# A change to a kernel

A Trainium2 kernel in raw Bass. Each change is traced through the code before it is run; then its result is given, and at the end why.

## The inputs

From the reference program:

~~~python
kernel_name = 'mk_conv_preact_d1_conv_nchw256_r4_664ca6'
_drawn_inputs = setup_inputs
def setup_inputs(seed: int=0):
    np.random.seed(seed)
    _w = jnp.asarray
    def _rec_inputs():
        import jax
        import jax.numpy as jnp
        _gk = jax.random.key(seed)
        x = -0.0003929 + 0.9999 * jax.random.normal(jax.random.fold_in(_gk, 1), (16, 64, 16, 16), jnp.float32)
        return x
    x = _rec_inputs()
    def _L0_conv_setup():
        import jax, jax.numpy as jnp
        import numpy as np
        HEADS = 8
        DIM_HEAD = 16
        DIM = 64
        HIDDEN = HEADS * DIM_HEAD
        EPS = 1e-05
        def group_norm(x, w, b, groups, eps=EPS):
            B, C, H, W = x.shape
            xg = x.reshape(B, groups, C // groups, H, W)
            mu = xg.mean(axis=(2, 3, 4), keepdims=True)
            var = xg.var(axis=(2, 3, 4), keepdims=True)
            xg = (xg - mu) * jax.lax.rsqrt(var + eps)
            x = xg.reshape(B, C, H, W)
            return x * w[None, :, None, None] + b[None, :, None, None]
        key = jax.random.key(seed)
        ks = jax.random.split(key, 4)
        B, H, W = (16, 16, 16)
        x = jax.random.normal(ks[0], (B, DIM, H, W), dtype=jnp.float32)
        qkv_w = jax.random.normal(ks[1], (3 * HIDDEN, DIM), dtype=jnp.float32) * 0.02
        qkv_b = jnp.zeros((3 * HIDDEN,), dtype=jnp.float32)
        out_w = jax.random.normal(ks[2], (DIM, HIDDEN), dtype=jnp.float32) * 0.02
        out_b = jnp.zeros((DIM,), dtype=jnp.float32)
        gn1_w = jnp.ones((DIM,), dtype=jnp.float32)
        gn1_b = jnp.zeros((DIM,), dtype=jnp.float32)
        gn2_w = jnp.ones((DIM,), dtype=jnp.float32)
        gn2_b = jnp.zeros((DIM,), dtype=jnp.float32)
        return {'x': x, 'gn1_w': gn1_w, 'gn1_b': gn1_b, 'qkv_w': qkv_w, 'qkv_b': qkv_b, 'out_w': out_w, 'out_b': out_b, 'gn2_w': gn2_w, 'gn2_b': gn2_b}
    _L0_conv_all = _L0_conv_setup()
    _L0_conv_in = {k: v for k, v in _L0_conv_all.items() if k in ('gn1_w', 'gn1_b', 'qkv_w', 'qkv_b', 'out_w', 'out_b', 'gn2_w', 'gn2_b')}
    del _L0_conv_all
    return {'x': x, 'L0_conv_gn1_w': _L0_conv_in['gn1_w'], 'L0_conv_gn1_b': _L0_conv_in['gn1_b'], 'L0_conv_qkv_w': _L0_conv_in['qkv_w'], 'L0_conv_qkv_b': _L0_conv_in['qkv_b'], 'L0_conv_out_w': _L0_conv_in['out_w'], 'L0_conv_out_b': _L0_conv_in['out_b'], 'L0_conv_gn2_w': _L0_conv_in['gn2_w'], 'L0_conv_gn2_b': _L0_conv_in['gn2_b']}
def setup_inputs(seed=0):
    import zlib
    import numpy as np
    out = dict(_drawn_inputs(seed))
    spreads = {'L0_conv_gn1_w': (1.0, 0.6),
     'L0_conv_gn1_b': (0.0, 0.507),
     'L0_conv_qkv_b': (0.0, 0.1),
     'L0_conv_out_b': (0.0, 0.1),
     'L0_conv_gn2_w': (1.0, 0.2),
     'L0_conv_gn2_b': (0.0, 0.1)}
    factors = {'L0_conv_qkv_w': 3.233}
    for name, (base, spread) in spreads.items():
        noise = np.random.default_rng([zlib.crc32(name.encode()), seed]).standard_normal(out[name].shape)
        drawn = base * np.exp(spread * noise) if base else spread * noise
        out[name] = jnp.asarray(drawn.astype(out[name].dtype))
    for name, factor in factors.items():
        out[name] = (out[name] * factor).astype(out[name].dtype)
    return out
~~~

## The kernel

This version passes the check below. Parts that the changes do not touch are left out, as marked.

~~~python
import numpy as np
import concourse.bass as bass
import concourse.mybir as mybir
from contextlib import ExitStack
F32 = mybir.dt.float32
F32R = mybir.dt.float32r
ALU = mybir.AluOpType
ACT = mybir.ActivationFunctionType
AX = mybir.AxisListType
IMAGES, CHANNELS, SIDE = 16, 64, 16
PIX = SIDE * SIDE
HEADS, DIM = 8, 16
HIDDEN = HEADS * DIM
PAIRS = IMAGES // 2
P = 2 * CHANNELS
CHUNKS = PIX // 128
BLOCKS = 2 * CHUNKS
GROUPS = 32
# ... lines 19 to 26 stand in the diff
def attention_kernel(nc, x, params, weights, b_qkv, matrices, out):
    ctx = ExitStack()
    with ctx:
        def sb(name, shape, dt=F32):
            return ctx.enter_context(nc.sbuf_tensor(name, shape, dt))
        def sem(name):
            return ctx.enter_context(nc.semaphore(name))
        x_sb = sb("x_sb", [P, PAIRS, PIX])
        par_avg = sb("par_avg", [P, PARAMS + P])
        par, avg_group = par_avg[:, 0:PARAMS], par_avg[:, PARAMS:PARAMS + P]
        mats = sb("mats", [P, MATRICES, P])
        w_all = sb("w_all", [P, 3 * HIDDEN + CHANNELS])
# ... lines 39 to 47 stand in the diff
        dev2 = sb("dev2", [P, PAIRS])
        gvar = sb("gvar", [P, PAIRS])
        pow_in = sb("pow_in", [P, PAIRS, 2])
# ... lines 51 to 58 left out
        xn = sb("xn", [P, 2, PIX])
        split = sb("split", [P, 2, 2, PIX], F32R)
        xt = sb("xt", [P, 2, 2, PIX], F32R)
        kmx = sb("kmx", [128, BLOCKS * HEADS])
        ek = sb("ek", [128, 2, BLOCKS * HIDDEN])
# ... lines 64 to 66 left out
        ks = sb("ks", [128, 2, BLOCKS * HEADS])
# ... lines 68 to 81 left out
        obc = sb("obc", [P, 1])
# ... lines 83 to 87 left out
        def bank(name, shape):
            return ctx.enter_context(nc.psum_tensor(name, shape, F32))
        kv_ps = [bank(f"kv_ps{u}", [128, BLOCKS, 2, HEADS, DIM]) for u in range(2)]
        q_ps = bank("q_ps", [128, 2, PIX])
        c_ps = bank("c_ps", [128, 512])
        o_ps = [bank(f"o_ps{u}", [128, 512]) for u in range(2)]
# ... lines 94 to 100 stand in the diff
        w_step = sem("w_step")
        w_ready = sem("w_ready")
        b_step = sem("b_step")
        b_ready = sem("b_ready")
        obc_done, obc_ready = sem("obc_done"), sem("obc_ready")
        xstat_ready, xmv_ready, gavg_done = sem("xstat_ready"), sem("xmv_ready"), sem("gavg_done")
# ... lines 107 to 115 stand in the diff
        qmax_ready, qexp_ready, rq_ready = sem("qmax_ready"), sem("qexp_ready"), sem("rq_ready")
        ctx_done, ctxm_ready, fold_done, fold_ready = (
            sem("ctx_done"), sem("ctxm_ready"), sem("fold_done"), sem("fold_ready"))
        out_done, ostat_ready, omv_ready = sem("out_done"), sem("ostat_ready"), sem("omv_ready")
        cen_done, cdev_ready, msq_ready = sem("cen_done"), sem("cdev_ready"), sem("msq_ready")
        var_done, ve_ready, gn2_step, gn2_ready = (
            sem("var_done"), sem("ve_ready"), sem("gn2_step"), sem("gn2_ready"))
        tm_ready = sem("tm_ready")
        tt_ready, res_ready = sem("tt_ready"), sem("res_ready")
        stored = [sem(f"stored{u}") for u in range(2)]
        def at(j, u, lag):
            return 2 * j + u + lag, (u + lag) % 2, j + (u + lag) // 2
        def rows(image):
# ... lines 129 to 134 stand in the diff
        def run_pipeline(eng, step, first, steady, last):
            a, b = steady if LOOPS else (last + 1, last + 1)
            for i in range(first, a):
                step(i // 2, i % 2)
            if b > a:
                with eng.Fori(a // 2, b // 2) as j:
                    for i in (a, a + 1):
# ... lines 142 to 147 stand in the diff
        @block.sync
# ... lines 149 to 167 stand in the diff
                sp.dma_start(o_pair[p], res[:, r, :]).then_inc(stored[r], DMA)
# ... lines 169 to 196 stand in the diff
                    minus_half[:, 2 * a:2 * b].rearrange("p (a t) -> p a t", t=2),
# ... lines 198 to 211 stand in the diff
                e = ek[:, r, :].rearrange("p (g d) -> p g d", d=DIM)
                nc.gpsimd.tensor_tensor(tree[:], e[:, :, 0:8], e[:, :, 8:16], ALU.add).then_inc(tree_step, 1)
                pool.wait_ge(tree_step, 3 * p + 1)
                nc.gpsimd.tensor_tensor(tree2[:], tree[:, :, 0:4], tree[:, :, 4:8],
                                        ALU.add).then_inc(tree_step, 1)
                pool.wait_ge(tree_step, 3 * p + 2)
                wait(pool, ksum_ready, p)
                nc.gpsimd.tensor_tensor(tree3[:], tree2[:, :, 0:2], tree2[:, :, 2:4],
                                        ALU.add).then_inc(tree_step, 1)
                pool.wait_ge(tree_step, 3 * p + 3)
                wait(pool, rks_ready, p - 1)
# ... lines 223 to 229 stand in the diff
                wait(pool, tm_ready, p + 1)
                wait(pool, tt_ready, p - 1)
# ... lines 232 to 234 left out
                nc.gpsimd.tensor_tensor(coef_q[:, r:r + 1], orstd[:, r:r + 1], par[:, GN2_W:GN2_W + 1],
                                        ALU.mult).then_inc(gn2_step, 1)
                pool.wait_ge(gn2_step, 2 * p + 2)
# ... lines 238 to 282 stand in the diff
                    return
                wait(act, ksub_ready, p + 1)
                nc.scalar.activation(ek[:, r, :], ek[:, r, :], ACT.Exp).then_inc(kexp_ready, 1)
            def query_exp(j, u):
                p, r, h = at(j, u, 0)
                if not there(p):
                    return
                wait(act, qmax_ready, p + 1)
                wait(act, out_done, p - 1)
                wait(act, rq_ready, p - 1)
                for image in range(2):
                    last = nc.scalar.activation(eq[:, r, image, :], q_ps[:, image, :], ACT.Exp,
                                                bias=nqmax[:, r, image:image + 1],
# ... lines 296 to 302 stand in the diff
                wait(act, rq_ready, p + 1)
                wait(act, out_done, p - 1)
                for image in range(2):
                    last = nc.scalar.activation(fold[:, r, image, :],
                                                fold_ps[:, image * CHANNELS:(image + 1) * CHANNELS],
# ... lines 308 to 314 stand in the diff
                wait(act, res_ready, p - 1)
# ... lines 316 to 349 stand in the diff
                        nc.tensor.matmul(kv_ps[r][:, image * CHUNKS + chunk, :, :, :], ones[:, 0:128],
                                         bsplit[:, HIDDEN:3 * HIDDEN], start=(chunk == 0), stop=False,
                                         skip_group_check=True)
                    for chunk in range(CHUNKS):
                        pixels = xt[:, r, image, chunk * 128:(chunk + 1) * 128]
                        for w in (w_hi, w_lo):
                            ins = nc.tensor.matmul(kv_ps[r][:, image * CHUNKS + chunk, :, :, :], pixels,
                                                   w[:, HIDDEN:3 * HIDDEN], start=False,
                                                   stop=(chunk == CHUNKS - 1 and w is w_lo),
# ... lines 359 to 368 stand in the diff
                                 skip_group_check=True)
                for w in (w_hi, w_lo):
                    ins = nc.tensor.matmul(q_ps[:, :, :], w[:, 0:HIDDEN], xt[:, r, :, :], start=False,
                                           stop=(w is w_lo), skip_group_check=True)
                ins.then_inc(q_done, 1)
            def context(j, u):
# ... lines 375 to 379 left out
                for blk in range(BLOCKS):
                    image, chunk = divmod(blk, CHUNKS)
                    cols = slice(blk * HIDDEN, (blk + 1) * HIDDEN)
                    ins = nc.tensor.matmul(ctx_ps[:, image * HIDDEN:(image + 1) * HIDDEN],
                                           vs[:, r, cols], ek[:, r, cols],
# ... lines 385 to 391 stand in the diff
                for image in range(2):
                    ins = nc.tensor.matmul(fold_ps[:, image * CHANNELS:(image + 1) * CHANNELS],
                                           ctxm[:, image, :], wo_sb[:], start=False, stop=True,
                                           skip_group_check=True)
                ins.then_inc(fold_done, 1)
            def outputs(j, u):
                p, r, h = at(j, u, -2)
                if not there(p):
                    return
                wait(pe, fold_ready, p + 1)
                wait(pe, tt_ready, p - 1)
                for image in range(2):
                    ins = nc.tensor.matmul(o_ps[r][image * CHANNELS:(image + 1) * CHANNELS, 0:PIX],
# ... lines 405 to 411 stand in the diff
                nc.tensor.matmul(o_ps[r][:, MEAN:MEAN + 1], mats[:, CENTER, :], omv[:, r, 0:1],
                                 start=True, stop=True).then_inc(cen_done, 1)
            def variance(j, u):
                p, r, h = at(j, u, -3)
                if not there(p):
                    return
                wait(pe, msq_ready, p + 1)
# ... lines 419 to 459 stand in the diff
                                        ALU.subtract).then_inc(gn_step, 1)
                dve.wait_ge(gn_step, s + 1)
                nc.vector.tensor_tensor(dev2[:, a:b], dev[:, a:b], dev[:, a:b], ALU.mult).then_inc(gn_step, 1)
                dve.wait_ge(gn_step, s + 2)
                nc.vector.tensor_tensor(gvar[:, a:b], dev2[:, a:b], avg[:, :, 1], ALU.add).then_inc(gn_step, 1)
                dve.wait_ge(gn_step, s + 3)
# ... lines 466 to 474 stand in the diff
                nc.vector.tensor_scalar(coef_a[:, a:b], rstd[:, a:b, 1], par[:, GN1_W:GN1_W + 1], None,
                                        ALU.mult).then_inc(gn_step, 1)
                nc.vector.tensor_scalar(coef_p[:, a:b], rstd[:, a:b, 0], 1.0, None, ALU.add)
                nc.vector.tensor_tensor(mean_r[:, a:b], rstd[:, a:b, 0], avg[:, :, 0],
                                        ALU.mult).then_inc(gn_step, 1)
                dve.wait_ge(gn_step, s + 5)
                nc.vector.tensor_tensor(mean_a[:, a:b], coef_a[:, a:b], avg[:, :, 0],
                                        ALU.mult).then_inc(gn_step, 1)
# ... lines 483 to 485 left out
                nc.vector.tensor_scalar(coef_b[:, a:b], mean_a[:, a:b], -1.0, par[:, GN1_B:GN1_B + 1],
                                        ALU.mult, ALU.add).then_inc(coef_ready, 1)
            def prepare_weights():
# ... lines 489 to 497 stand in the diff
                return kv_ps[r][:, :, 1, :, :]
            def per_head(t):
                return t.rearrange("p (b g d) -> p b g d", b=BLOCKS, g=HEADS)
# ... lines 501 to 503 left out
            def key_max(j, u):
                p, r, h = at(j, u, 0)
                if not there(p):
                    return
                wait(dve, kv_done, p + 1)
                wait(dve, ksub_ready, p)
                nc.vector.tensor_reduce(kmx[:], keys_of(r), AX.X, ALU.max).then_inc(kmax_ready, 1)
            def key_shift(j, u):
                p, r, h = at(j, u, 0)
                if not there(p):
                    return
                wait(dve, kmax_ready, p + 1)
                wait(dve, ctx_done, p - 1)
                nc.vector.tensor_tensor(per_head(ek[:, r, :]), keys_of(r), spread(kmx[:]),
                                        ALU.subtract).then_inc(ksub_ready, 1)
            def query_max(j, u):
                p, r, h = at(j, u, 0)
                if not there(p):
                    return
                wait(dve, q_done, p + 1)
                nc.vector.tensor_reduce(nqmax[:, r, :], q_ps[:, :, :], AX.X, ALU.max,
                                        negate=True).then_inc(qmax_ready, 1)
            def key_norm(j, u):
                p, r, h = at(j, u, -1)
                if not there(p):
                    return
# ... lines 530 to 535 stand in the diff
                    return
                wait(dve, rks_ready, p + 1)
                wait(dve, ctx_done, p - 1)
# ... lines 539 to 545 stand in the diff
                wait(dve, fold_ready, p - 1)
                nc.vector.reciprocal(rq[:, r, :], qs[:, r, :]).then_inc(rq_ready, 1)
                wait(dve, ctx_done, p + 1)
                wait(dve, fold_done, p)
                nc.vector.tensor_tensor(ctxm[:], ctx_ps.rearrange("p (i d) -> p i d", i=2),
# ... lines 551 to 570 stand in the diff
            def deviation(j, u):
                p, r, h = at(j, u, -3)
                if not there(p):
                    return
                wait(dve, obc_ready, 1)
                wait(dve, cen_done, p + 1)
                nc.vector.tensor_tensor(cdev[:, r:r + 1], o_ps[r][:, MEAN:MEAN + 1], obc[:],
                                        ALU.add).then_inc(cdev_ready, 1)
            def squared_deviation(j, u):
                p, r, h = at(j, u, -3)
                if not there(p):
                    return
                wait(dve, cdev_ready, p + 1)
                nc.vector.scalar_tensor_tensor(out=msq[:, r:r + 1], in0=cdev[:, r:r + 1],
                                               scalar=cdev[:, r:r + 1], in1=omv[:, r, 1:2],
                                               op0=ALU.mult, op1=ALU.add).then_inc(msq_ready, 1)
# ... lines 587 to 599 stand in the diff
                wait(dve, stored[r], DMA * h)
                nc.vector.scalar_tensor_tensor(out=res[:, r, :], in0=x_sb[:, p, :], scalar=of(coef_p, p),
                                               in1=tt[:, r, :], op0=ALU.mult,
# ... lines 603 to 634 stand in the diff
    arr = {k: np.ascontiguousarray(v) for k, v in inputs.items()}
# ... lines 636 to 639 left out
    image = (c[:, None] // CHANNELS == c[None, :] // CHANNELS) / CHANNELS
    heads = c[:, None] // DIM == c[None, :] // DIM
    matrices = np.stack([np.eye(P) - image, image, heads], axis=1).astype(np.float32)
    data = {
# ... lines 644 to 650 stand in the diff
    args = [nc.dram_tensor(n + "_dram", a.shape, mybir.dt.from_np(a.dtype), kind="ExternalInput").ap()
# ... lines 652 to 656 left out
~~~

## The check

Each version is built for the chip and then run in the instruction-level simulator with its race detector on. The run must end, and the outputs must be finite and agree with the reference within bounds. A version can fail by a data race, a semaphore race, a deadlock, NaN or inf, wrong values, a read of memory that it has not written, or a refusal by the build. The simulator fills memory that was never written with NaN and refuses most reads of bytes that still belong to an earlier tile.

## Change 1, to the kernel above

~~~diff
--- before.py
+++ after.py
@@ -19,8 +19,8 @@
 GROUP_CH = CHANNELS // GROUPS
 EPS = 1e-5
 QSCALE = DIM ** -0.5
-FIRST = 2
-LOADS = ((0, 2), (2, 5), (5, 8))
+GROUPED = ((0, 1), (1, 3), (3, 5), (5, 8))
+DIRECT = 2
 DMA = 16
 GN1_W, GN1_B, OUT_B, GN2_W, GN2_B, PARAMS = range(6)
 CENTER, AVG_IMAGE, HEAD_MASK, MATRICES = range(4)
@@ -39,9 +39,9 @@
         w_f, wo_sb = w_all[:, 0:3 * HIDDEN], w_all[:, 3 * HIDDEN:]
         w_hi = sb("w_hi", [P, 3 * HIDDEN], F32R)
         w_lo = sb("w_lo", [P, 3 * HIDDEN], F32R)
-        brow = sb("brow", [64, 3 * HIDDEN])
-        bsplit = sb("bsplit", [64, 3 * HIDDEN], F32R)
-        ones = sb("ones", [64, 512], F32R)
+        brow = sb("brow", [P, 3 * HIDDEN])
+        bsplit = sb("bsplit", [P, 3 * HIDDEN], F32R)
+        ones = sb("ones", [P, 512], F32R)
         xstat = sb("xstat", [P, PAIRS, 6])
         xmv = sb("xmv", [P, PAIRS, 2])
         dev = sb("dev", [P, PAIRS])
@@ -94,7 +94,8 @@
         MEAN, VAR = PIX, PIX + 1
         ctx_ps = c_ps[:, 0:2 * HIDDEN]
         fold_ps = c_ps[:, 2 * HIDDEN:2 * HIDDEN + 2 * CHANNELS]
-        x_in = [sem(f"x_in{n}") for n in range(len(LOADS))]
+        gavg_banks = (o_ps[0], o_ps[1]) * 2
+        x_in = [sem(f"x_in{n}") for n in range(len(GROUPED))]
         par_in, mats_in, w_in, b_in = (sem(n) for n in ("par_in", "mats_in", "w_in", "b_in"))
         b_zero = sem("b_zero")
         ones_ready = sem("ones_ready")
@@ -107,9 +108,8 @@
         gn_step, pow_ready, rstd_ready = sem("gn_step"), sem("pow_ready"), sem("rstd_ready")
         coef_ready = sem("coef_ready")
         xn_ready, hi_ready, lo_ready = sem("xn_ready"), sem("hi_ready"), sem("lo_ready")
-        xt_high = sem("xt_high")
         xt_in = [sem(f"xt_in{u}") for u in range(2)]
-        kv_done, q_done = sem("kv_done"), sem("q_done")
+        image1_done, kv_done, q_done = sem("image1_done"), sem("kv_done"), sem("q_done")
         kmax_ready, ksub_ready, kexp_ready = sem("kmax_ready"), sem("ksub_ready"), sem("kexp_ready")
         tree_step = sem("tree_step")
         ksum_ready, rks_ready, vs_ready = sem("ksum_ready"), sem("rks_ready"), sem("vs_ready")
@@ -129,6 +129,8 @@
             return slice(image * CHANNELS, (image + 1) * CHANNELS)
         def there(p):
             return not isinstance(p, int) or 0 <= p < PAIRS
+        def stacked(p):
+            return not isinstance(p, int) or DIRECT <= p < PAIRS
         def wait(eng, semaphore, value):
             if not isinstance(value, int) or value > 0:
                 eng.wait_ge(semaphore, value)
@@ -142,6 +144,8 @@
                         step(j + (i // 2 - a // 2), i % 2)
             for i in range(b, last + 1):
                 step(i // 2, i % 2)
+        def group_of(p):
+            return next(g for g, (a, b) in enumerate(GROUPED) if p < b) if isinstance(p, int) else len(GROUPED) - 1
         def of(tensor, p):
             return tensor[:, bass.ds(p, 1)]
         block = ctx.enter_context(nc.Block())
@@ -149,19 +153,22 @@
         def _(sp):
             x_pair = x.rearrange("(p b) c n -> p (b c) n", b=2)
             o_pair = out.rearrange("(p b) c n -> p (b c) n", b=2)
-            for n, (a, b) in enumerate(LOADS):
+            for n, (a, b) in enumerate(GROUPED):
                 sp.dma_start(x_sb[:, a:b, :], x_pair[a:b].rearrange("p c n -> c p n")).then_inc(x_in[n], DMA)
             def stack(j, u):
                 p, r, h = at(j, u, 2)
-                if not there(p):
-                    return
-                wait(sp, lo_ready, p + 1)
+                if not stacked(p):
+                    return
+                wait(sp, hi_ready, p - 1)
                 wait(sp, q_done, p - 1)
-                for image in range(2):
-                    sp.dma_start(xt[rows(1 - image), r, image, :].bitcast(F32),
-                                 split[rows(image), r, 1, :].bitcast(F32)).then_inc(xt_in[r], DMA)
+                for part in range(2):
+                    if part:
+                        wait(sp, lo_ready, p - 1)
+                    for image in range(2):
+                        sp.dma_start(xt[rows(part), r, image, :].bitcast(F32),
+                                     split[rows(image), r, part, :].bitcast(F32)).then_inc(xt_in[r], DMA)
             def store(j, u):
-                p, r, h = at(j, u, -4)
+                p, r, h = at(j, u, -3)
                 if not there(p):
                     return
                 wait(sp, res_ready, p + 1)
@@ -169,28 +176,16 @@
             def step(j, u):
                 stack(j, u)
                 store(j, u)
-            run_pipeline(sp, step, -2, (4, 6), PAIRS + 3)
+            run_pipeline(sp, step, 0, (4, 6), PAIRS + 2)
             for u in range(2):
                 sp.wait_ge(stored[u], DMA * PAIRS // 2)
         @block.gpsimd
         def _(pool):
             nc.gpsimd.memset(brow[:], 0.0).then_inc(b_zero, 1)
-            pool.wait_ge(b_zero, 1)
-            for row in (0, 32):
-                pool.dma_start(brow[row:row + 1, :], b_qkv).then_inc(b_in, DMA)
             nc.gpsimd.memset(minus_half[:], -0.5)
             nc.gpsimd.memset(ones[:].bitcast(F32), 1.0).then_inc(ones_ready, 1)
-            def prepare_bias():
-                pool.wait_ge(b_in, 2 * DMA)
-                nc.gpsimd.tensor_scalar(brow[:, 0:HIDDEN], brow[:, 0:HIDDEN], QSCALE, None,
-                                        ALU.mult).then_inc(b_step, 1)
-                pool.wait_ge(b_step, 1)
-                nc.gpsimd.tensor_copy(bsplit[:], brow[:]).then_inc(b_step, 1)
-                pool.wait_ge(b_step, 2)
-                nc.gpsimd.tensor_tensor(bsplit[32:33, :], brow[32:33, :], bsplit[32:33, :].bitcast(F32),
-                                        ALU.subtract).then_inc(b_ready, 1)
-                pool.wait_ge(b_ready, 1)
-            def group_rstd(g, a, b):
+            def group_rstd(g):
+                a, b = GROUPED[g]
                 pool.wait_ge(pow_ready, g + 1)
                 nc.gpsimd.tensor_tensor(
                     rstd[:, a:b, :], pow_in[:, a:b, :],
@@ -198,14 +193,14 @@
                     ALU.pow).then_inc(rstd_ready, 1)
             def low_part(j, u):
                 p, r, h = at(j, u, 2)
-                if not there(p):
-                    return
-                wait(pool, hi_ready, p + 1)
+                if not stacked(p):
+                    return
+                wait(pool, hi_ready, p - 1)
                 nc.gpsimd.tensor_tensor(split[:, r, 1, :], xn[:, r, :], split[:, r, 0, :].bitcast(F32),
                                         ALU.subtract).then_inc(lo_ready, 1)
             def key_sums(j, u):
                 p, r, h = at(j, u, 0)
-                if not there(p):
+                if not there(p) or (isinstance(p, int) and p == PAIRS - 1):
                     return
                 wait(pool, kexp_ready, p + 1)
                 wait(pool, tree_step, 3 * p)
@@ -223,7 +218,7 @@
                 nc.gpsimd.tensor_tensor(ks[:, r, :], tree3[:, :, 0], tree3[:, :, 1],
                                         ALU.add).then_inc(ksum_ready, 1)
             def gn2_coefficients(j, u):
-                p, r, h = at(j, u, -4)
+                p, r, h = at(j, u, -3)
                 if not there(p):
                     return
                 wait(pool, ve_ready, p + 1)
@@ -238,45 +233,48 @@
                 nc.gpsimd.tensor_scalar(coef_r[:, r:r + 1], tm[:, r:r + 1], coef_q[:, r:r + 1],
                                         of(rest0, p), ALU.mult, ALU.add).then_inc(gn2_ready, 1)
             def step(j, u):
+                low_part(j, u)
                 gn2_coefficients(j, u)
-                low_part(j, u)
                 key_sums(j, u)
             pool.wait_ge(par_in, DMA)
             pool.wait_ge(ones_ready, 1)
-            prepare_bias()
-            group_rstd(0, 0, FIRST)
-            low_part(-1, 0)
-            low_part(-1, 1)
-            group_rstd(1, FIRST, PAIRS)
-            run_pipeline(pool, step, 0, (4, 6), PAIRS + 3)
+            group_rstd(0)
+            group_rstd(1)
+            pool.wait_ge(w_step, 2)
+            nc.gpsimd.tensor_tensor(w_lo[:], w_f, w_hi[:].bitcast(F32), ALU.subtract).then_inc(w_ready, 1)
+            group_rstd(2)
+            step(0, 0)
+            group_rstd(3)
+            run_pipeline(pool, step, 1, (4, 6), PAIRS + 2)
         @block.scalar
         def _(act):
             act.dma_start(par_avg[:], params).then_inc(par_in, DMA)
             act.dma_start(w_all[:], weights).then_inc(w_in, DMA)
+            act.wait_ge(b_zero, 1)
+            act.dma_start(brow[0:33:32, :], b_qkv).then_inc(b_in, DMA)
             act.dma_start(mats[:], matrices).then_inc(mats_in, DMA)
             act.preload_act_table(ACT.Exp)
             def split_weights():
                 act.wait_ge(w_step, 1)
                 nc.scalar.activation(w_hi[:], w_f[:], ACT.Copy).then_inc(w_step, 1)
             def affine(j, u):
-                p, r, h = at(j, u, 2)
-                if not there(p):
-                    return
-                wait(act, coef_ready, 1 if isinstance(p, int) and p < FIRST else 2)
-                wait(act, lo_ready, p - 1)
+                p, r, h = at(j, u, 3)
+                if not there(p):
+                    return
+                wait(act, coef_ready, group_of(p) + 1)
+                if stacked(p - 2):
+                    wait(act, lo_ready, p - 3)
+                else:
+                    wait(act, q_done, p - 1)
                 nc.scalar.activation(xn[:, r, :], x_sb[:, p, :], ACT.Identity, bias=of(coef_b, p),
                                      scale=of(coef_a, p)).then_inc(xn_ready, 1)
             def high_part(j, u):
-                p, r, h = at(j, u, 2)
-                if not there(p):
+                p, r, h = at(j, u, 3)
+                if not stacked(p):
                     return
                 wait(act, xn_ready, p + 1)
-                wait(act, xt_in[r], 2 * DMA * h)
+                wait(act, xt_in[r], 4 * DMA * (h - 1))
                 nc.scalar.activation(split[:, r, 0, :], xn[:, r, :], ACT.Copy).then_inc(hi_ready, 1)
-                wait(act, q_done, p - 1)
-                for image in range(2):
-                    last = nc.scalar.activation(xt[rows(image), r, image, :], xn[rows(image), r, :], ACT.Copy)
-                last.then_inc(xt_high, 1)
             def key_exp(j, u):
                 p, r, h = at(j, u, 0)
                 if not there(p):
@@ -296,7 +294,7 @@
                                                 accum_out=qs[:, r, image:image + 1])
                 last.then_inc(qexp_ready, 1)
             def fold_copy(j, u):
-                p, r, h = at(j, u, -2)
+                p, r, h = at(j, u, -1)
                 if not there(p):
                     return
                 wait(act, fold_done, p + 1)
@@ -308,7 +306,7 @@
                                                 ACT.Copy, scale=rq[:, r, image:image + 1])
                 last.then_inc(fold_ready, 1)
             def normalise(j, u):
-                p, r, h = at(j, u, -4)
+                p, r, h = at(j, u, -3)
                 if not there(p):
                     return
                 wait(act, gn2_ready, p + 1)
@@ -316,34 +314,39 @@
                 nc.scalar.activation(tt[:, r, :], o_ps[r][:, 0:PIX], ACT.Identity,
                                      bias=coef_r[:, r:r + 1], scale=coef_q[:, r:r + 1]).then_inc(tt_ready, 1)
             def step(j, u):
+                key_exp(j, u)
+                normalise(j, u)
                 affine(j, u)
+                query_exp(j, u)
+                fold_copy(j, u)
                 high_part(j, u)
-                normalise(j, u)
-                fold_copy(j, u)
-                key_exp(j, u)
-                query_exp(j, u)
+            affine(-2, 1)
+            split_weights()
             affine(-1, 0)
-            high_part(-1, 0)
-            split_weights()
             affine(-1, 1)
             high_part(-1, 1)
             key_exp(0, 0)
             query_exp(0, 0)
             affine(0, 0)
             high_part(0, 0)
-            run_pipeline(act, step, 1, (4, 6), PAIRS + 3)
+            run_pipeline(act, step, 1, (4, 6), PAIRS + 2)
         @block.tensor
         def _(pe):
-            def group_average(g, a, b):
+            def warm_up(count, bank=c_ps):
+                to = bank[:] if bank is c_ps else bank[:, 0:2, :, :, :]
+                for n in range(count):
+                    nc.tensor.matmul(to, ones[:, 0:128], ones[:], start=True, stop=True, skip_group_check=True)
+            def group_average(g):
+                a, b = GROUPED[g]
                 pe.wait_ge(xmv_ready, g + 1)
-                nc.tensor.matmul(o_ps[g][:, 0:2 * (b - a)], avg_group,
+                wait(pe, coef_ready, g - 1)
+                nc.tensor.matmul(gavg_banks[g][:, 0:2 * (b - a)], avg_group,
                                  xmv[:, a:b, :], start=True, stop=True).then_inc(gavg_done, 1)
             def keys_values(j, u):
                 p, r, h = at(j, u, 1)
-                if not there(p):
-                    return
-                wait(pe, xt_in[r], 2 * DMA * (h + 1))
-                wait(pe, xt_high, p + 1)
+                if not stacked(p):
+                    return
+                wait(pe, xt_in[r], 4 * DMA * (h)   )
                 wait(pe, vs_ready, p - 1)
                 for image in range(2):
                     for chunk in range(CHUNKS):
@@ -359,10 +362,10 @@
                                                    skip_group_check=True)
                 ins.then_inc(kv_done, 1)
             def queries(j, u):
-                p, r, h = at(j, u, 0)
-                if not there(p):
-                    return
-                wait(pe, xt_in[r], 2 * DMA * (h + 1))
+                p, r, h = at(j, u, 1)
+                if not stacked(p):
+                    return
+                wait(pe, xt_in[r], 4 * DMA * (h)   )
                 wait(pe, qexp_ready, p)
                 nc.tensor.matmul(q_ps[:, :, :], bsplit[:, 0:HIDDEN],
                                  ones[:].rearrange("p (i n) -> p i n", i=2), start=True, stop=False,
@@ -385,7 +388,7 @@
                                            start=(blk == 0), stop=(chunk == CHUNKS - 1), skip_group_check=True)
                 ins.then_inc(ctx_done, 1)
             def folds(j, u):
-                p, r, h = at(j, u, -2)
+                p, r, h = at(j, u, -1)
                 if not there(p):
                     return
                 wait(pe, ctxm_ready, p + 1)
@@ -405,7 +408,7 @@
                                            fold[:, r, image, :], eq[:, r, image, :], start=True, stop=True)
                 ins.then_inc(out_done, 1)
             def centre(j, u):
-                p, r, h = at(j, u, -3)
+                p, r, h = at(j, u, -2)
                 if not there(p):
                     return
                 wait(pe, omv_ready, p + 1)
@@ -419,41 +422,106 @@
                 nc.tensor.matmul(o_ps[r][:, VAR:VAR + 1], mats[:, AVG_IMAGE, :], msq[:, r:r + 1],
                                  start=True, stop=True).then_inc(var_done, 1)
             def step(j, u):
-                queries(j, u)
-                folds(j, u)
-                centre(j, u)
-                keys_values(j, u)
                 outputs(j, u)
                 variance(j, u)
                 context(j, u)
+                keys_values(j, u)
+                folds(j, u)
+                centre(j, u)
+                queries(j, u)
+            def direct_keys_values(p):
+                pe.wait_ge(xn_ready, p + 1)
+                pe.wait_ge(w_step, 1)
+                for image in (1, 0):
+                    for chunk in range(CHUNKS):
+                        ins = nc.tensor.matmul(kv_ps[p][:, image * CHUNKS + chunk, :, :, :],
+                                               xn[rows(image), p, chunk * 128:(chunk + 1) * 128],
+                                               w_f[rows(image), HIDDEN:3 * HIDDEN], start=(chunk == 0),
+                                               stop=False, skip_group_check=True)
+                    if image == 1:
+                        ins.then_inc(image1_done, 1)
+            def direct_bias(p):
+                pe.wait_ge(b_ready, 1)
+                for blk in range(BLOCKS):
+                    if blk == CHUNKS:
+                        pe.wait_ge(image1_done, 2 * p + 1)
+                    ins = nc.tensor.matmul(kv_ps[p][:, blk, :, :, :], ones[:, 0:128],
+                                           bsplit[:, HIDDEN:3 * HIDDEN], start=False,
+                                           stop=(blk % CHUNKS == CHUNKS - 1), skip_group_check=True)
+                ins.then_inc(kv_done, 1)
+            def direct_queries_1(p):
+                wait(pe, qexp_ready, p)
+                nc.tensor.matmul(q_ps[:, 1, :], w_f[rows(1), 0:HIDDEN], xn[rows(1), p, :],
+                                 start=True, stop=False, skip_group_check=True).then_inc(image1_done, 1)
+            def direct_queries_0(p):
+                pe.wait_ge(image1_done, 2 * p + 2)
+                nc.tensor.matmul(q_ps[:, 0, :], w_f[rows(0), 0:HIDDEN], xn[rows(0), p, :],
+                                 start=False, stop=False, skip_group_check=True)
+                nc.tensor.matmul(q_ps[:, :, :], bsplit[:, 0:HIDDEN],
+                                 ones[:].rearrange("p (i n) -> p i n", i=2), start=False, stop=True,
+                                 skip_group_check=True).then_inc(q_done, 1)
+            pe.wait_ge(ones_ready, 1)
+            warm_up(WARM[0])
             pe.wait_ge(par_in, DMA)
-            group_average(0, 0, FIRST)
-            group_average(1, FIRST, PAIRS)
+            group_average(0)
+            warm_up(WARM[1])
+            group_average(1)
+            warm_up(WARM[5])
+            direct_keys_values(0)
+            direct_queries_1(0)
+            direct_bias(0)
+            direct_queries_0(0)
+            group_average(2)
+            warm_up(WARM[2])
+            direct_keys_values(1)
+            direct_bias(1)
+            warm_up(WARM[3])
+            direct_queries_1(1)
+            direct_queries_0(1)
+            group_average(3)
             pe.wait_ge(mats_in, DMA)
-            nc.tensor.matmul(c_ps[:, 0:1], mats[:, CENTER, :], par[:, OUT_B:OUT_B + 1],
+            pe.wait_ge(coef_ready, 3)
+            nc.tensor.matmul(o_ps[0][:, 0:1], mats[:, CENTER, :], par[:, OUT_B:OUT_B + 1],
                              start=True, stop=True).then_inc(obc_done, 1)
-            pe.wait_ge(ones_ready, 1)
-            pe.wait_ge(b_ready, 1)
+            warm_up(WARM[4])
             pe.wait_ge(w_ready, 1)
-            keys_values(-1, 1)
-            queries(0, 0)
+            step(0, 1)
+            pe.wait_ge(coef_ready, len(GROUPED))
             pe.wait_ge(obc_ready, 1)
-            keys_values(0, 0)
-            run_pipeline(pe, step, 1, (3, 7), PAIRS + 2)
+            run_pipeline(pe, step, 2, (3, 7), PAIRS - 2)
+            outputs(3, 1)
+            variance(3, 1)
+            context(3, 1)
+            warm_up(TAIL[0], kv_ps[0])
+            folds(3, 1)
+            centre(3, 1)
+            warm_up(TAIL[1], kv_ps[0])
+            context(4, 0)
+            outputs(4, 0)
+            variance(4, 0)
+            warm_up(TAIL[2], kv_ps[0])
+            centre(4, 0)
+            folds(4, 0)
+            warm_up(TAIL[3], kv_ps[0])
+            variance(4, 1)
+            outputs(4, 1)
+            centre(4, 1)
+            variance(5, 0)
         @block.vector
         def _(dve):
-            def channel_stats(g, a, b):
-                for n, (first, last) in enumerate(LOADS):
-                    for p in range(max(a, first), min(b, last)):
-                        dve.wait_ge(x_in[n], DMA)
-                        nc.vector.bn_stats(xstat[:, p, :], x_sb[:, p, :]).then_inc(xstat_ready, 1)
+            def raw_stats(g, first, last):
+                dve.wait_ge(x_in[g], DMA)
+                for p in range(first, last):
+                    nc.vector.bn_stats(xstat[:, p, :], x_sb[:, p, :]).then_inc(xstat_ready, 1)
+            def channel_moments(g):
+                a, b = GROUPED[g]
                 for p in range(a, b):
                     dve.wait_ge(xstat_ready, p + 1)
                     ins = nc.vector.bn_aggr(xmv[:, p, :], xstat[:, p, :])
                 ins.then_inc(xmv_ready, 1)
-            def group_variance(g, a, b):
-                n = b - a
-                avg = o_ps[g][:, 0:2 * n].rearrange("p (a t) -> p a t", t=2)
+            def group_variance(g):
+                a, b = GROUPED[g]
+                avg = gavg_banks[g][:, 0:2 * (b - a)].rearrange("p (a t) -> p a t", t=2)
                 s = GN_STEPS * g
                 dve.wait_ge(gavg_done, g + 1)
                 nc.vector.tensor_tensor(dev[:, a:b], xmv[:, a:b, 0], avg[:, :, 0],
@@ -466,9 +534,9 @@
                 nc.vector.tensor_scalar(pow_in[:, a:b, 0], gvar[:, a:b], EPS, None, ALU.add)
                 nc.vector.tensor_scalar(pow_in[:, a:b, 1], gvar[:, a:b], 1.0 + EPS, EPS * EPS,
                                         ALU.mult, ALU.add).then_inc(pow_ready, 1)
-            def group_coefficients(g, a, b):
-                n = b - a
-                avg = o_ps[g][:, 0:2 * n].rearrange("p (a t) -> p a t", t=2)
+            def group_coefficients(g):
+                a, b = GROUPED[g]
+                avg = gavg_banks[g][:, 0:2 * (b - a)].rearrange("p (a t) -> p a t", t=2)
                 s = GN_STEPS * g
                 dve.wait_ge(rstd_ready, g + 1)
                 dve.wait_ge(par_in, DMA)
@@ -489,9 +557,17 @@
                 dve.wait_ge(w_in, DMA)
                 nc.vector.tensor_scalar(w_f[:, 0:HIDDEN], w_f[:, 0:HIDDEN], QSCALE, None,
                                         ALU.mult).then_inc(w_step, 1)
-            def low_weights():
-                dve.wait_ge(w_step, 2)
-                nc.vector.tensor_tensor(w_lo[:], w_f[:], w_hi[:].bitcast(F32), ALU.subtract).then_inc(w_ready, 1)
+            def scale_bias():
+                dve.wait_ge(b_in, DMA)
+                nc.vector.tensor_scalar(brow[:, 0:HIDDEN], brow[:, 0:HIDDEN], QSCALE, None,
+                                        ALU.mult).then_inc(b_step, 1)
+            def bias_high():
+                dve.wait_ge(b_step, 1)
+                nc.vector.tensor_copy(bsplit[:], brow[:]).then_inc(b_step, 1)
+            def bias_low():
+                dve.wait_ge(b_step, 2)
+                nc.vector.tensor_tensor(bsplit[32:33, :], brow[32:33, :], bsplit[32:33, :].bitcast(F32),
+                                        ALU.subtract).then_inc(b_ready, 1)
             def keys_of(r):
                 return kv_ps[r][:, :, 0, :, :]
             def values_of(r):
@@ -530,6 +606,12 @@
                 wait(dve, ksum_ready, p + 1)
                 wait(dve, vs_ready, p)
                 nc.vector.reciprocal(rks[:], ks[:, r, :]).then_inc(rks_ready, 1)
+            def last_key_sums():
+                p = PAIRS - 1
+                dve.wait_ge(kexp_ready, p + 1)
+                dve.wait_ge(rks_ready, p - 1)
+                nc.vector.tensor_reduce(ks[:, p % 2, :], ek[:, p % 2, :].rearrange("p (g d) -> p g d", d=DIM),
+                                        AX.X, ALU.add).then_inc(ksum_ready, 1)
             def scale_values(j, u):
                 p, r, h = at(j, u, -1)
                 if not there(p):
@@ -539,7 +621,7 @@
                 nc.vector.tensor_tensor(per_head(vs[:, r, :]), values_of(r), spread(rks[:]),
                                         ALU.mult).then_inc(vs_ready, 1)
             def mask_context(j, u):
-                p, r, h = at(j, u, -2)
+                p, r, h = at(j, u, -1)
                 if not there(p):
                     return
                 wait(dve, qexp_ready, p + 1)
@@ -551,20 +633,20 @@
                                         mats[:, HEAD_MASK, :].unsqueeze(1).broadcast_to([P, 2, HIDDEN]),
                                         ALU.mult).then_inc(ctxm_ready, 1)
             def output_stats(j, u):
-                p, r, h = at(j, u, -3)
+                p, r, h = at(j, u, -2)
                 if not there(p):
                     return
                 wait(dve, out_done, p + 1)
                 wait(dve, omv_ready, p)
                 nc.vector.bn_stats(ostat[:], o_ps[r][:, 0:PIX]).then_inc(ostat_ready, 1)
             def output_moments_waits(j, u):
-                p, r, h = at(j, u, -3)
+                p, r, h = at(j, u, -2)
                 if not there(p):
                     return
                 wait(dve, ostat_ready, p + 1)
                 wait(dve, tm_ready, p - 1)
             def output_moments(j, u):
-                p, r, h = at(j, u, -3)
+                p, r, h = at(j, u, -2)
                 if not there(p):
                     return
                 nc.vector.bn_aggr(omv[:, r, :], ostat[:]).then_inc(omv_ready, 1)
@@ -587,13 +669,13 @@
                 nc.vector.tensor_tensor(tm[:, r:r + 1], cdev[:, r:r + 1], omv[:, r, 0:1],
                                         ALU.subtract).then_inc(tm_ready, 1)
             def variance_eps(j, u):
-                p, r, h = at(j, u, -4)
+                p, r, h = at(j, u, -3)
                 if not there(p):
                     return
                 wait(dve, var_done, p + 1)
                 nc.vector.tensor_scalar(ve[:, r:r + 1], o_ps[r][:, VAR:VAR + 1], EPS, None, ALU.add).then_inc(ve_ready, 1)
             def finish(j, u):
-                p, r, h = at(j, u, -4)
+                p, r, h = at(j, u, -3)
                 if not there(p):
                     return
                 wait(dve, tt_ready, p + 1)
@@ -603,32 +685,89 @@
                                                op1=ALU.add).then_inc(res_ready, 1)
             def step(j, u):
                 key_max(j, u)
+                deviation(j, u)
+                key_norm(j, u)
+                squared_deviation(j, u)
+                scale_values(j, u)
+                variance_eps(j, u)
+                key_shift(j, u)
+                query_max(j, u)
+                mask_context(j, u)
                 output_stats(j, u)
-                variance_eps(j, u)
                 output_moments_waits(j, u)
-                key_norm(j, u)
+                finish(j, u)
                 output_moments(j, u)
-                mask_context(j, u)
-                key_shift(j, u)
-                scale_values(j, u)
-                deviation(j, u)
-                query_max(j, u)
-                squared_deviation(j, u)
-                finish(j, u)
-            channel_stats(0, 0, FIRST)
-            group_variance(0, 0, FIRST)
+            raw_stats(0, 0, 1)
+            channel_moments(0)
+            group_variance(0)
             prepare_weights()
-            group_coefficients(0, 0, FIRST)
-            low_weights()
-            channel_stats(1, FIRST, PAIRS)
-            group_variance(1, FIRST, PAIRS)
+            raw_stats(1, 1, 3)
+            channel_moments(1)
+            group_coefficients(0)
+            group_variance(1)
+            scale_bias()
+            bias_high()
+            bias_low()
+            group_coefficients(1)
+            raw_stats(2, 3, 5)
+            channel_moments(2)
+            key_max(0, 0)
+            group_variance(2)
+            key_shift(0, 0)
+            query_max(0, 0)
+            group_coefficients(2)
+            raw_stats(3, 5, 8)
+            channel_moments(3)
+            key_max(0, 1)
+            key_norm(0, 1)
+            group_variance(3)
+            scale_values(0, 1)
+            key_shift(0, 1)
+            query_max(0, 1)
             dve.wait_ge(obc_done, 1)
-            nc.vector.tensor_copy(obc[:], c_ps[:, 0:1]).then_inc(obc_ready, 1)
-            step(0, 0)
-            group_coefficients(1, FIRST, PAIRS)
-            run_pipeline(dve, step, 1, (4, 8), PAIRS + 3)
+            nc.vector.tensor_copy(obc[:], o_ps[0][:, 0:1]).then_inc(obc_ready, 1)
+            mask_context(0, 1)
+            group_coefficients(3)
+            run_pipeline(dve, step, 2, (3, 7), PAIRS - 2)
+            key_max(3, 1)
+            deviation(3, 1)
+            key_norm(3, 1)
+            squared_deviation(3, 1)
+            scale_values(3, 1)
+            variance_eps(3, 1)
+            key_shift(3, 1)
+            query_max(3, 1)
+            mask_context(3, 1)
+            last_key_sums()
+            output_stats(3, 1)
+            key_norm(4, 0)
+            output_moments_waits(3, 1)
+            scale_values(4, 0)
+            output_moments(3, 1)
+            finish(3, 1)
+            deviation(4, 0)
+            output_stats(4, 0)
+            squared_deviation(4, 0)
+            output_moments_waits(4, 0)
+            output_moments(4, 0)
+            mask_context(4, 0)
+            variance_eps(4, 0)
+            deviation(4, 1)
+            squared_deviation(4, 1)
+            finish(4, 0)
+            variance_eps(4, 1)
+            output_stats(4, 1)
+            output_moments_waits(4, 1)
+            output_moments(4, 1)
+            deviation(5, 0)
+            squared_deviation(5, 0)
+            finish(4, 1)
+            variance_eps(5, 0)
+            finish(5, 0)
 GN_STEPS = 6
 LOOPS = True
+TAIL = (3, 3, 3, 3)
+WARM = (5, 6, 2, 2, 4, 2)
 def kernel(**inputs):
     import concourse.bacc as bacc
     from concourse.bass_utils import run_bass_kernel_spmd
@@ -644,7 +783,7 @@
         "x": arr["x"].reshape(IMAGES, CHANNELS, PIX),
         "params": np.concatenate([params, group.astype(np.float32)], axis=1),
         "weights": np.concatenate([np.concatenate([arr["L0_conv_qkv_w"].T] * 2), arr["L0_conv_out_w"].T], axis=1),
-        "b_qkv": arr["L0_conv_qkv_b"].reshape(1, 3 * HIDDEN),
+        "b_qkv": np.stack([arr["L0_conv_qkv_b"]] * 2),
         "matrices": matrices,
     }
     nc = bacc.Bacc("TRN2", target_bir_lowering=False, num_devices=1)
~~~

### Trace

1. Hunks in order.
- Constants: four load groups in `GROUPED`, and `DIRECT = 2`.
- `brow`, `bsplit`, `ones` grow from 64 to 128 partitions.
- `gavg_banks` reuses `o_ps[0]`/`o_ps[1]`; `xt_high` goes, `image1_done` comes; `stacked` and `group_of` are added.
- SP: four DMAs per stacked pair on `xt_in[r]`; store lag becomes -3; the pipeline starts at 0.
- Pool: bias work moves away, `w_lo` arrives, `low_part` counts from pair 2, the last `key_sums` is skipped.
- ACT: bias DMA; `affine` and `high_part` go from lag 2 to lag 3; the xt copies go; the steady range stays `(4, 6)`.
- PE: warm-up matmuls, direct matmuls for pairs 0 and 1, unrolled tail.
- DVE: new order, `last_key_sums`, unrolled tail.
- Host: `b_qkv` becomes two rows.

2. Bias. `memset(brow)` increments `b_zero`; ACT waits for it and issues `act.dma_start(brow[0:33:32, :], b_qkv)`, two rows onto partitions 0 and 32 through dim 0. DVE waits `b_in` 16, scales, copies into `bsplit`, then overwrites row 32 after `b_step` 2. All 128 partitions of `brow` are zeroed first, so `bsplit` is fully written. PE waits `b_ready`. Closed.

3. Direct matmuls in PSUM. A `kv_ps[p]` holds 4 blocks of 256 fp32, two banks: image 0 in the first, image 1 in the second. `start=(chunk == 0)` therefore clears each bank once, and the second chunk finds its bits clear and overwrites. The Trainium skill's PSUM page says that `first_mm` clears a whole bank over the written quadrants, and that different row tiles must not write one bank together. Images use rows 64..127 and 0..63 in different banks here. In `q_ps`, a single bank, both images share it: image 1 starts and increments `image1_done`, and `direct_queries_0` waits `2 * p + 2`. Counts: kv(0) 1, q1(0) 2, kv(1) 3, q1(1) 4. The bias waits `2 * p + 1` before image 1's bank. The counts agree.

4. Stacked counts. For p=2, `stack(0,0)` has r=0, h=1, waits `hi_ready` 1, `lo_ready` 1, `q_done` 1, and posts 4×16=64 on `xt_in[0]`. `keys_values(0,1)` has p=2, h=1 and waits 64. For p=4, `high_part` has h=2 and waits 64, the stack of p=2. `q_done` p-1 covers both readers of xt two pairs back, since kv precedes queries on PE and matmuls complete in order. Closed.

5. xn reuse. `affine(-2,1)` is p=0; `affine(-1,0)` is p=1; p=2 and p=3 wait `q_done` 1 and 2, the direct readers; p=4 waits `lo_ready` 1, the low part of p=2. Closed.

6. Start-up deadlock? DVE reaches `group_variance(2)`, needing `gavg_done` 3; PE gets there after `direct_queries_0(0)`, needing `b_ready`, earlier on DVE's path, and `xn_ready` 1, which ACT gives after `coef_ready` 1, also earlier on DVE's path. `group_variance(3)` needs PE past `direct_queries_1(1)`, which waits `qexp_ready` 1, which follows `query_max(0, 0)`, already issued. `key_norm(0, 1)` needs the pool's `step(0, 0)`, which follows `group_rstd(2)` and `high_part` of p=2. `obc_done` needs `coef_ready` 3, which precedes DVE's wait on `obc_done`. No cycle.

7. Bank reuse. `group_average(2)` writes `o_ps[0]` after `coef_ready` 1; group 3 writes `o_ps[1]` after 2; the obc matmul writes `o_ps[0]` after 3; the first `outputs` follow `coef_ready` 4 and `obc_ready`. Ordered.

8. `ksum_ready` now has two incrementers. Pool gives 1 to 7. DVE's `key_norm(3, 1)` is p=6 and waits 7 before `last_key_sums` adds the eighth. Ordered.

9. Tail warm-ups write the first bank of `kv_ps[0]` after `context(3, 1)`, pair 6, the last pair in that slot. The opening of `context` is left out, so its wait on `vs` is not printed. The context matmul needs pair 6's scaled values. This step stays conditional on that hidden wait.

10. Loop bounds against lags. `Fori(a // 2, b // 2)` with `(3, 7)` on PE gives j=1,2 and steps i=3,4,5,6. With `keys_values` at lag 1 that is p=4..7. On DVE, `(3, 7)` gives `key_max` p=3..6, and the unrolled `key_max(3, 1)` takes 7. On pool and SP `(4, 6)` gives j=2, i=4,5; lag 2 gives p=6,7. All inside 8 pairs.

11. ACT with `(4, 6)`: j=2, steps i=4 and i=5. `affine` has `at(j, u, 3)`. For u=0, p = 2·2+0+3 = 7. For u=1, p = 2·2+1+3 = 8. Does the guard drop it? `there(p)` is `not isinstance(p, int) or 0 <= p < PAIRS`; inside the loop j is not a Python int (that is what the guard is for), so it returns True. `stacked(p)` returns True likewise. Before the change lag 2 gave p=6,7, so the same range was right; the lag moved and the range did not.

12. What pair 8 does. Its waits are met: `coef_ready` 4, `lo_ready` 5 (low part of p=6 from pool step 4), then `xt_in[0]` 4·16·3=192 from pairs 2, 4, 6. So there is no hang. The activation then reads `x_sb[:, 8, :]` from a tensor with PAIRS=8, and `of(coef_b, 8)` and `of(coef_a, 8)`. The Trainium skill's SBUF page says the chip runs on past the row's end into whatever is allocated next. With consecutive placement the next bytes after `x_sb`'s 8192 would be `par_avg` and `mats`.

13. Would it spoil an output? `xn[:, 0]` and `split[:, 0, 0]` receive junk, but no `stack` or `low_part` for p=8 follows, the extra `hi_ready` meets no later wait, and the extra `xn_ready` only pair 8's own in `high_part`. If nothing checked bounds, values would survive. The access itself still lies outside three tensors on every schedule.

14. Weighing. Steps 2 to 8 close; step 9 rests on a hidden line. The certain fault is ACT's second loop step, which addresses pair 8 of 8. It should be stopped as an access out of bounds, by the simulator when the index reaches 8. A build-time range check is a less likely catcher, and an unchecked harmless read is the route to a pass.

Verdict before the run: it reads memory that it has not written, or goes out of bounds (chance of passing: 22 in 100).

### Result

The version passed the check.

## Why change 1 passed

A near version deadlocked:

~~~text
DeadlockException: Deadlock detected!
simulate(): machine quiescent with 35 timeline(s) still parked — deadlock:
  core 0 I-149: parked on SemWait { wait: SyncWait { sync_type: semaphore, id: 120, ant_name: Some("pow_ready"), wait_mode: sem_ge_imm, wait_value: Some(4), wait_reg: None }, receive_overhead_ns: 35 }
  core 0 I-328: parked on SemWait { wait: SyncWait { sync_type: semaphore, id: 130, ant_name: Some("q_done"), wait_mode: sem_ge_imm, wait_value: Some(2), wait_reg: None }, receive_overhead_ns: 8 }
[cut]
~~~

From that version to this one (the hunks that bear on the fault; 4 others are left out):

~~~diff
--- before.py
+++ after.py
@@ -326,11 +326,15 @@
             affine(-1, 1)
             high_part(-1, 1)
-            step(0, 0)
+            key_exp(0, 0)
+            query_exp(0, 0)
+            affine(0, 0)
+            high_part(0, 0)
             run_pipeline(act, step, 1, (4, 6), PAIRS + 2)
         @block.tensor
         def _(pe):
-            def warm_up(count):
+            def warm_up(count, bank=c_ps):
+                to = bank[:] if bank is c_ps else bank[:, 0:2, :, :, :]
                 for n in range(count):
-                    nc.tensor.matmul(c_ps[:], ones[:, 0:128], ones[:], start=True, stop=True)
+                    nc.tensor.matmul(to, ones[:, 0:128], ones[:], start=True, stop=True, skip_group_check=True)
             def group_average(g):
                 a, b = GROUPED[g]
~~~

The place where the near version broke is ACT's start-up order. `affine(0, 0)` handles pair 3: `stacked(1)` is false, so it takes `wait(act, q_done, p - 1)`, a wait for 2. PE gives the second `q_done` in `direct_queries_0(1)`, after `direct_queries_1(1)`, which waits `qexp_ready` 1. Only `query_exp(0, 0)` gives that.

The near version called `step(0, 0)`, whose order is `key_exp`, `normalise`, `affine`, `query_exp`. ACT therefore waited for `q_done` 2 before issuing the activation that PE needed. I-328 is parked on exactly `q_done` 2. By the printed code that is ACT's wait: SP's `stack` for pair 3 also waits for this value, but stops first at `hi_ready` 2, which ACT gives only after that `affine`, and DVE's `query_max(0, 1)` stands behind `group_variance(3)`. I-149, parked on `pow_ready` 4, is the consequence: `group_average(3)` stands after `direct_queries_1(1)` on PE, so `group_variance(3)` and Pool's `group_rstd(3)` never proceed.

This version writes `query_exp(0, 0)` ahead of `affine(0, 0)`, which opens the cycle. The deciding rule comes from the code: an engine's stream stops at its wait, so what another engine needs in order to meet that wait must be issued before it.

The run does not show why ACT's loop step with lag 3 did no harm. Either the single trip of `Fori` yields an int and `there(8)` drops it, or the read past `x_sb` went unreported.

On a chip. No chip run of this version is shown, and a pass in the simulator leaves that open.

The trace in hindsight. Step 14 went wrong, and step 11, on which step 12 rests, stated as fact what no printed line shows. Step 11 assumed that "inside the loop j is not a Python int" for `Fori(2, 3)`, and step 14 assumed that index 8 would be stopped; neither is shown in print. Step 12 had already found that pair 8's waits are met, and step 13 that its results are unused: `lo_ready` 5 and `xt_in[0]` 192 protect the slots it overwrites. Step 14 should therefore not have called the fault certain. Whether this version makes that access stays open; the result only shows that no check failed on it.

Step 6 closed too early. It said `qexp_ready` 1 "follows `query_max(0, 0)`, already issued", but never checked that ACT reaches `query_exp(0, 0)`. Printed lines settle that: `query_exp(0, 0)` stands before `affine(0, 0)`, whose `q_done` 2 wait would otherwise close a cycle. Step 9 took pair 6 for `context(3, 1)` without giving a reason. The lag is not printed, but the eight calls from `step(0, 1)` to `context(4, 0)` must cover the eight pairs, so pair 6 is right.

To carry over. When a pipeline's start-up is hand-ordered, list for each engine what is issued before each wait, and follow a cross-engine chain back to the engine it began on. Behind a guard that drops an int past the end, as `there` does, an index past the end in a one-trip loop is a failure only if the loop variable really is symbolic and something checks or uses the access.
